# A change to a kernel

A Trainium2 kernel in raw Bass. Each change is traced through the code before it is run; then its result is given, and at the end why.

## The kernel

This version passes the check below. Parts that the changes do not touch are left out, as marked.

~~~python
import math
from collections import deque
from contextlib import ExitStack
import concourse.bass as bass
from concourse import mybir
class Item:
    def __init__(self, at, per, c, total):
        self.at, self.per, self.c, self.total = at, per, c, total
        self.index = c if at is None else at * per + c
    def of(self, ring, passes=0):
        slot = self.c % ring
        n = self.c // ring + passes * len(range(slot, self.total, ring))
# ... lines 13 to 17 left out
def run_steps(eng, per_turn, stages):
    def events(turn):
        found = []
        for order, (lag, stage, items, total, lo, hi) in enumerate(stages):
# ... lines 22 to 26 left out
    def run(turn, at):
        for _, order, i, _ in events(turn):
            lag, stage, items, total, lo, hi = stages[order]
# ... lines 30 to 33 left out
    first = min((s[0] + s[4]) // s[2] for s in stages)
    end = max(-(-(s[0] + s[5]) // s[2]) for s in stages)
    kinds = [([(p, o) for p, o, _, _ in events(t)], any(e[3] for e in events(t))) for t in range(first, end)]
    t = first
    while t < end:
# ... lines 39 to 41 left out
        if stretch >= 3 and t > 0:
            with eng.Fori(t, t + stretch) as at:
                run(t, at)
        else:
            for s in range(t, t + stretch):
                run(s, None)
        t += stretch
class Plan:
# ... lines 50 to 56 stand in the diff
            return n_nodes * (min(max(rank, 0.0), n_edges) / n_edges) ** 2
        def most(count):
# ... lines 59 to 105 stand in the diff
                n = min(4, self.tiles_of[i] - t)
                q = len(self.quads)
                self.quads.append((i, self.slot_of[i] + t, t, n))
                for u in range(n):
                    lo, hi = self.bands[self.slot_of[i] + t + u]
                    for b in range(lo // block, -(-hi // block)):
                        p0, p1 = (max(lo, b * block) - b * block) // slabs, (min(hi, (b + 1) * block) - b * block) // slabs
                        use.append((place[b], q, u, b, p0, p1 - p0))
        self.last_pair, self.first_use, self.last_use = [0] * len(self.quads), [blocks] * len(self.quads), [0] * len(self.quads)
        for m, (pos, q, u, b, p0, pw) in enumerate(sorted(use)):
            self.pairs.append((q, u, b, p0, pw))
            self.pairs_at[pos].append(m)
            self.last_pair[q] = m
# ... lines 119 to 134 stand in the diff
                self.runs[-1][2] += 1
            else:
                self.runs.append([i, b, 1])
        self.hots, self.hot_of, open_at = [], [], {}
        for m, (q, u, b, p0, pw) in enumerate(self.pairs):
            h = open_at.get((q, u))
            if h is not None and self.hots[h][3] + pw <= part:
                self.hot_of.append((h, self.hots[h][3]))
# ... lines 143 to 148 left out
class Count:
    def __init__(self):
        self.n = 0
    def up(self, by=1):
        self.n += by
        return self.n
def gnn_kernel(nc, x, src, dst, edge_attr, w0, b0, g0, be0, w1, b1, g1, be1, mw1, mb1, mw2, mb2, out):
    fp32, fp16, bf16, i32 = mybir.dt.float32, mybir.dt.float16, mybir.dt.bfloat16, mybir.dt.int32
# ... lines 157 to 160 left out
    ds = bass.ds
    N, D = x.shape
    E = src.shape[0]
    P, S = 128, 8
    BLOCK = P * S
# ... lines 166 to 168 left out
    U = 4
    GROUP = P * U
# ... lines 171 to 173 left out
    WIDE = D + 1
    SPARE = PADDED
    COLS = BLOCKS * S
    HALF = COLS // 2
    EPS = 1e-5
    HS = S // 2 * D
    HB = BLOCK // 2
# ... lines 181 to 184 left out
    BATCHES = -(-BLOCKS // 4)
    X_RING, Y_RING, HOTS, QUADS, ATTRS, ROWS_P = 10, 10, 6, 12, 5, 4
    HIGHS = 5
    CHUNK = 24
# ... lines 189 to 195 stand in the diff
    CHUNKS = [(t, min(CHUNK, TILES - t), S * max(hi - lo for lo, hi in plan.spans[t:t + CHUNK]))
              for t in range(0, TILES, CHUNK)]
    HOT_COLS = max(c for _, _, c in CHUNKS)
# ... lines 199 to 204 stand in the diff
    accum_d, accum_w = (nc.dram_tensor(n, (PADDED + GROUP, w), fp32, kind="Internal").ap()
                        for n, w in (("accum_d", D), ("accum_w", WIDE)))
# ... lines 207 to 212 stand in the diff
    def wide(t, w):
        return t[:, 0:S * w].rearrange("p (s d) -> p s d", s=S)
    def row(v):
        return v.rearrange("(a d) -> a d", a=1)
# ... lines 217 to 220 left out
    def groups(lag, stage):
        return (lag, stage, 4, GROUPS, 0, GROUPS)
    def behind(r, lead):
# ... lines 224 to 226 left out
        def blocks(d, stage, lo=0, hi=BLOCKS):
# ... lines 228 to 239 left out
    with ctx:
        held.append(ctx)
        def sb(name, shape, dt=fp32):
            return held[-1].enter_context(nc.sbuf_tensor(name, shape, dt))
        def sbs(name, n, shape, dt=fp32):
            return [sb(f"{name}{i}_", shape, dt) for i in range(n)]
        def sem(name):
            return held[-1].enter_context(nc.semaphore(name))
        def sems(name, n):
            return [sem(f"{name}{i}") for i in range(n)]
        in_band = sb("in_band", [1, 1], i32)
        ps = [ctx.enter_context(nc.psum_tensor(f"ps{i}", [P, 2, 512], fp32)) for i in range(4)]
# ... lines 252 to 257 stand in the diff
        applied, cols_done, scales_done, spread_done = (
# ... lines 259 to 265 stand in the diff
            held.append(fast)
            ident_f = sb("ident_f", [P, P])
# ... lines 268 to 285 left out
            with early:
                held.append(early)
                ones = sb("ones", [P, P])
                edge_rows, edge_rowsf = sb("edge_rows", [P, 4, P], i32), sb("edge_rowsf", [P, 4, P])
                base_node = sb("base_node", [P, TILES])
                e_part, e_high, e_low, e_rel = (
                    sb(n, [P, TILES], i32) for n in ("e_part", "e_high", "e_low", "e_rel"))
# ... lines 293 to 296 left out
                zeros_b = sb("zeros_b", [P, HALF], fp16)
# ... lines 298 to 305 stand in the diff
                fits, deg_sum = sb("fits", [P, 1]), sb("deg_sum", [P, 1])
# ... lines 307 to 311 left out
            z_f = sbs("z_f", 2, [P, BLOCK])
            attr_f = sbs("attr_f", ATTRS, [P, 4 * D])
# ... lines 314 to 317 left out
            quad_in, attr_in, out_stored = sems("quad_in", QUADS), sems("attr_in", ATTRS), sems("out_stored", Y_RING)
            self_done, summed_f, skip_done, messages, out_done, quad_split, high_done = (
                sem(n) for n in ("self_done", "summed_f", "skip_done", "messages", "out_done",
                                 "quad_split", "high_done"))
            kept = sems("kept", X_RING)
            x_shifted, gained_f = sem("x_shifted"), sem("gained_f")
            pair_done, hot_ready_f, evicted, projected, tanh_done, normed_f = (
                sem(n) for n in ("pair_done", "hot_ready_f", "evicted", "projected", "tanh_done", "normed_f"))
# ... lines 326 to 329 left out
        with general:
# ... lines 331 to 358 left out
            place = sb("place", [P, GROUP])
            before = sb("before", [P, U, GROUP], bf16)
# ... lines 361 to 389 left out
            mean2_b, mdiff_b, m2sum_b, mdiff2_b, var_b, rstd_b, ln_b_b = (
                sbs(n + "_b", 4, [P, S]) for n in ("mean2", "mdiff", "m2sum", "mdiff2", "var", "rstd", "ln_b"))
            edges_in, EDGES_IN_0 = lin_in, 16 * 3
            weights_in, WEIGHTS_IN_0 = fast_weights, 16 * 12
            spare_zeroed, SPARE_ZEROED_0 = dst_in, 16 * SUPERS
            consts_ready, CONSTS_READY_0 = deg_summed, 1
            fill, FILL_0 = counted, SUPERS
            ones_ready, ONES_READY_0 = root_known, 2
# ... lines 398 to 404 stand in the diff
            part_taken = sems("part_taken", 2)
            hot_used = sems("hot_used", 2)
# ... lines 407 to 415 stand in the diff
            d_ab = sem("d_ab")
# ... lines 417 to 430 left out
        def all_done(eng, ring_sems, total, passes, value):
            for j, s in enumerate(ring_sems):
                eng.wait_ge(s, value * passes * len(range(j, total, len(ring_sems))))
        def block_cols(i):
            return slice(i * S, (i + 1) * S)
        def slabs(t, w):
# ... lines 437 to 446 left out
        def stored_before(stage, n):
            blocks = sum(min(4, BLOCKS - 4 * m) for m in range(n % 3, BATCHES, 3))
# ... lines 449 to 464 left out
        def quad_landed(layer, q):
            slot, n = quad_slot(layer, q)
# ... lines 467 to 470 left out
        def high_free(eng, turn):
            if turn >= HIGHS:
                b_layer, b_q = divmod(turn - HIGHS, QUAD_N)
                eng.wait_ge(pair_done, b_layer * PAIRS + plan.last_pair[b_q] + 1)
        def hot_view(slot, pw):
            return hot[slot][:, 0:S * pw].rearrange("e (s p) -> e s p", p=pw)
        def prologue_sync(sp):
            sp.dma_start(edge_rows[:, 0:3, :], dst[0:WHOLE * P].rearrange("(g p e) -> p g e", p=P, e=P)).then_inc(lin_in, 16)
            sp.wait_ge(dve_part, TAIL_CLEARED)
            sp.dma_start(edge_rows[0:FULL - WHOLE, 3, :], dst[WHOLE * P:FULL * P].rearrange("(p e) -> p e", e=P)
                         ).then_inc(lin_in, 16)
            sp.dma_start(edge_rows[FULL - WHOLE:FULL - WHOLE + 1, 3, 0:E - FULL * P], row(dst[FULL * P:E])
                         ).then_inc(lin_in, 16)
            for tile, w, b in ((w0a_f, w0, b0), (mw2a_f, mw2, mb2)):
                sp.dma_start(tile[0:D, :], w).then_inc(fast_weights, 16)
                sp.dma_start(tile[D:D + 1, :], row(b)).then_inc(fast_weights, 16)
            sp.dma_start(w1s_f[:, :], w1).then_inc(fast_weights, 16)
            sp.dma_start(w1a_f[D + 2:D + 3, :], row(b1)).then_inc(fast_weights, 16)
            sp.dma_start(mw1s_f[:, :], mw1).then_inc(fast_weights, 16)
            for tile, v in ((mb1s_f, mb1), (g0c_f, g0)):
                sp.dma_start(tile[:, :], v.rearrange("(d a) -> d a", a=1)).then_inc(fast_weights, 16)
# ... lines 492 to 509 stand in the diff
                                 ).then_inc(stored[k // 4 % 3], 16)
# ... lines 511 to 514 left out
        def fast_sync(sp):
            for layer in range(2):
                table_written(sp, layer)
                w = (D + 1, D + 3)[layer]
                table, to, to_w = ((table0, table1, D + 3), (table1, table2, D + 2))[layer]
# ... lines 520 to 543 left out
                for i in range(-3, BLOCKS + lag):
# ... lines 545 to 552 left out
                    if k >= 0:
                        if layer == 0:
                            sp.wait_ge(applied, BLOCKS + k + 1)
                        sp.wait_ge(cols_done, (layer + 1) * BATCHES + k // 4 + 1)
# ... lines 557 to 562 stand in the diff
                    k = i + 3
                    if k >= 4:
# ... lines 565 to 567 left out
                    sp.dma_start(in_f[k % 4][:, 0:S * (D + 2)], rows(table2, plan.at[k])).then_inc(in_ready[k % 4], 16)
                for q in plan.quads_at[i + 2] if 0 <= i + 2 < BLOCKS else ():
# ... lines 570 to 580 stand in the diff
                    parts = parts_at(k)
                    sp.dma_start(rows(out, plan.at[k], parts),
                                 y_f[k % Y_RING][0:parts, :, :].rearrange("p s d -> p (s d)")
                                 ).then_inc(out_stored[k % Y_RING], 16)
# ... lines 585 to 590 stand in the diff
            pool.affine_select(out=ident_f[:, :], in_=ident_f[:, :], compare_op=ALU.not_equal, fill=1.0,
                               base=0, pattern=[[-1, P]], channel_multiplier=1).then_inc(pool_set, 1)
            t = 0
            while t < TILES:
                lo, first = plan.spans[t][0], t
                while t < TILES and plan.spans[t][0] == lo:
                    t += 1
                last = pool.memset(base_node[:, first:t], float(lo * BLOCK))
            last.then_inc(pool_set, 1)
            pool.memset(zeros_b[:, :], 0.0)
            pool.iota(count_p[:, :, :], [[1, P], [0, CHUNK]], base=0, channel_multiplier=0,
# ... lines 602 to 610 stand in the diff
            pool.memset(band_lo[:, :], 0.0)
            pool.memset(band_hi[:, :], 0.0).then_inc(pool_set, 1)
            pool.wait_ge(pool_set, SET_EMPTY)
            bands = sorted(plan.bands.items())
            first = len(bands) // 2
            def set_bands(some):
                for slot, (lo, hi) in some:
                    pool.memset(band_lo[:, slot:slot + 1], float(lo))
                    last = pool.memset(band_hi[:, slot:slot + 1], float(hi))
                if some[-1] == bands[-1]:
                    last.then_inc(pool_set, 1)
# ... lines 622 to 642 left out
        def spread(eng, i):
# ... lines 644 to 650 left out
        def vector_parts(dve):
            step = Count()
# ... lines 653 to 704 left out
            def small0(n, at):
# ... lines 706 to 711 left out
                at = step.up()
# ... lines 713 to 716 left out
                mean_read[id(stat_a[j])] = scales_done, n + 1
                yield True
# ... lines 719 to 727 stand in the diff
                dve.wait_ge(pe_part, TURNED_EDGES)
                dve.tensor_tensor(e_rel[:, :], ps[1][:, 0, 0:TILES], base_node[:, :], ALU.subtract).then_inc(v_step, 1)
                dve.wait_ge(v_step, step.up())
# ... lines 731 to 733 left out
                dve.wait_ge(v_step, step.up())
                dve.tensor_copy(part_h[:, :], e_part[:, :])
                dve.tensor_tensor(col_h[:, :], e_high[:, :], e_low[:, :], ALU.add).then_inc(v_step, 1)
                dve.wait_ge(v_step, step.up())
                dve.wait_ge(pool_set, SET_COUNTS)
# ... lines 739 to 747 left out
                for i, b, n in plan.runs:
                    h, c = divmod(b * S, HALF)
                    last = dve.tensor_scalar(deg_f[:, i * S:(i + n) * S], ps[0][:, h, c:c + n * S], 1.0, None, ALU.add)
                    if i + n in (16, BLOCKS):
                        last.then_inc(dve_part, 1)
            def roots(first, end, known):
# ... lines 754 to 756 left out
                dve.wait_ge(v_step, step.up())
                dve.tensor_tensor(sq_f[:, cols], recip_f[:, cols], recip_f[:, cols], ALU.mult).then_inc(v_step, 1)
                dve.wait_ge(v_step, step.up())
                dve.scalar_tensor_tensor(out=root_f[:, cols], in0=sq_f[:, cols], scalar=-0.5, in1=deg_f[:, cols],
                                         op0=ALU.mult, op1=ALU.mult).then_inc(v_step, 1)
                dve.wait_ge(v_step, step.up())
                dve.scalar_tensor_tensor(out=ds2[:, cols, 0], in0=root_f[:, cols], scalar=1.5, in1=recip_f[:, cols],
                                         op0=ALU.add, op1=ALU.mult).then_inc(v_step, 1)
                dve.wait_ge(v_step, step.up())
                dve.tensor_tensor(ds2[:, cols, 1], ds2[:, cols, 0], deg_f[:, cols], ALU.mult).then_inc(v_step, 1)
                dve.wait_ge(v_step, step.up())
# ... lines 768 to 777 stand in the diff
                dve.tensor_scalar(turn_w1[:, 0:1], g0c_f[:, :], -1.0, None, ALU.mult).then_inc(dve_part, 1)
            def take_w1():
                dve.wait_ge(pe_part, TURNED_W1)
# ... lines 781 to 789 stand in the diff
                dve.wait_ge(pe_part, TURNED_SRC)
                dve.tensor_copy(src_of[:, :], ps[1][:, 1, 0:SLOTS])
                dve.wait_ge(v_step, step.up())
                dve.wait_ge(pool_set, SET_BANDS)
                dve.tensor_tensor(above[:, :], dst_of[:, :], band_lo[:, :], ALU.is_ge)
                dve.tensor_tensor(within[:, :], dst_of[:, :], band_hi[:, :], ALU.is_lt).then_inc(v_step, 1)
                dve.wait_ge(v_step, step.up())
                dve.scalar_tensor_tensor(out=above[:, :], in0=above[:, :], scalar=1.0, in1=within[:, :], op0=ALU.mult,
# ... lines 798 to 807 stand in the diff
                    dve.wait_ge(x0_in[n % len(x0_in)], 16 * (n // len(x0_in) * 4 + len(range(4 * n, min(4 * n + 4, BLOCKS)))))
# ... lines 809 to 811 left out
                    if at:
                        waiting.append(small0(n, at))
# ... lines 814 to 816 left out
            def layers():
                def split_quad(layer, q):
                    n, w = plan.quads[q][3], (D + 1, D + 3, D + 2)[layer]
                    g, _ = quad_slot(layer, q)
# ... lines 821 to 837 left out
                def one_hots(layer, i):
                    for m in plan.pairs_at[i]:
                        h, begun = plan.hot_of[m]
                        if begun:
                            continue
                        q, u, first, pw = plan.hots[h]
                        slot, turn = hot_slot(layer, h)
# ... lines 845 to 928 left out
                def take_messages(i):
                    for q in plan.quads_at[i]:
                        n = plan.quads[q][3]
                        g, _ = quad_slot(2, q)
# ... lines 933 to 963 left out
                        skip(i)
# ... lines 965 to 976 stand in the diff
            act.activation(root_f[:, FIRST_COLS:COLS], deg_f[:, FIRST_COLS:COLS], ACT.Sqrt).then_inc(root_known, 1)
            act.activation(deg_copy[:, :], deg_f[:, :], ACT.Identity, accum_out=deg_sum[:, :]).then_inc(deg_summed, 1)
# ... lines 979 to 981 left out
            for i in range(BLOCKS):
                k, n = i % len(x0_f), i // 4
                to = row_slabs(i, D + 1)
# ... lines 985 to 992 left out
                act.activation(to[:, 0:ROWS_P, 0:D], x0_f[k][:, 0:ROWS_P, :], ACT.Relu).then_inc(applied, 1)
        def fast_scalar(act):
# ... lines 995 to 997 left out
            def evict(layer, i):
                w = (D + 1, D + 3, D)[layer]
                done = layer * BLOCKS + i
# ... lines 1001 to 1019 left out
            def scale_rows(i):
                n = i // 4
                to, y = row_slabs(i, D + 3), y_f[i % Y_RING]
# ... lines 1023 to 1079 left out
            def hide(i):
                for h in range(2):
# ... lines 1082 to 1084 left out
                    act.activation(hid_f[i % 2][0:D, h * HB:(h + 1) * HB], ps[2][0:D, h, :], ACT.Relu,
                                   bias=mb1s_f[:, :]).then_inc(hidden_done, 1)
# ... lines 1087 to 1097 left out
        def prologue_tensor(pe):
# ... lines 1099 to 1108 left out
            for m, (t0, n, c) in enumerate(CHUNKS):
# ... lines 1110 to 1112 left out
                for t in range(n):
                    b, e = plan.spans[t0 + t]
                    for h in range(2):
                        lo, hi = max(b * S, h * HALF), min(e * S, (h + 1) * HALF)
# ... lines 1117 to 1124 left out
            pe.wait_ge(counted, SUPERS)
            pe.matmul(ps[2][:, 0, 0:SUPERS], ones[:, :], counts[:, :], start=True, stop=True).then_inc(pe_part, 1)
            pe.wait_ge(dve_part, W1_READY)
            pe.matmul(ps[3][0:2, 0, 0:D], turn_w1[:, :], w1s_f[:, :], start=True, stop=True).then_inc(pe_part, 1)
            pe.wait_ge(dve_part, DST_READY)
            turn(dst_rowsf, 0)
            pe.wait_ge(dve_part, SRC_READY)
            turn(src_rowsf, 1)
# ... lines 1133 to 1138 stand in the diff
                acc = ps[(layer * BLOCKS + i) % 2]
                w = (D + 1, D + 3, D)[layer]
                if layer < 2:
                    earlier = layer * len(range(i % 4, BLOCKS, 4))
                    pe.wait_ge(in_ready[i % 4], 16 * (earlier + i // 4 + 1))
                    own = slabs(in_f[i % 4], w)
# ... lines 1145 to 1154 left out
            def gather_edges(layer, i):
                acc = ps[(layer * BLOCKS + i) % 2]
                w, wide_w = (D, D + 2, D)[layer], (D + 1, D + 3, D + 2)[layer]
                for m in plan.pairs_at[i]:
                    q, u, _, p0, pw = plan.pairs[m]
                    h_n, at = plan.hot_of[m]
                    slot, turn = hot_slot(layer, h_n)
# ... lines 1162 to 1172 left out
            def project(layer, i):
                w = (D + 1, D + 3)[layer]
                to = ps[2 + i % 2]
# ... lines 1176 to 1452 left out
        def general_vector(dve):
# ... lines 1454 to 1502 left out
            def variance(st, m2, md, ms, md2, va, step, src_t, var_ready, passes=0):
                def stage(it):
                    j, _ = it.of(4, passes)
                    s, done = step, 3 * (it.index + passes * BLOCKS)
# ... lines 1507 to 1519 left out
                    dve.scalar_tensor_tensor(out=va[j][:, :], in0=ms[j][:, :], scalar=1.0 / D, in1=md2[j][:, :],
                                             op0=ALU.mult, op1=ALU.add).then_inc(var_ready[j], 1)
# ... lines 1522 to 1536 left out
            def apply0(it):
                j, n = it.of(4)
                dve.wait_ge(c_ab[j], 2 * n + 2)
                for i in range(ROWS_V):
# ... lines 1541 to 1547 stand in the diff
            def one_round(r, lead):
                blocks, halves, at_step = behind(r, lead)
# ... lines 1550 to 1574 left out
                def take_rows(it):
# ... lines 1576 to 1876 left out
        block = ctx.enter_context(nc.Block())
# ... lines 1878 to 1908 left out
def kernel(**inputs):
# ... lines 1910 to 1914 left out
    for name in _INS:
        a = np.ascontiguousarray(inputs[name])
        arrays[f"in_{name}"] = a
        args.append(nc.dram_tensor(f"in_{name}", a.shape, mybir.dt.from_np(a.dtype), kind="ExternalInput").ap())
    x = inputs["x"]
    args.append(nc.dram_tensor("out_0", x.shape, mybir.dt.float32, kind="ExternalOutput").ap())
    gnn_kernel(nc, *args)
    return run_bass_kernel_spmd(nc, [arrays], core_ids=[0]).results[0]["out_0"]
~~~

## The check

Each version is built for the chip and then run in the instruction-level simulator with its race detector on. The run must end, and the outputs must be finite and agree with the reference within bounds. A version can fail by a data race, a semaphore race, a deadlock, NaN or inf, wrong values, a read of memory that it has not written, or a refusal by the build. The simulator fills memory that was never written with NaN and refuses most reads of bytes that still belong to an earlier tile.

## Change 1, to the kernel above

~~~diff
--- before.py
+++ after.py
@@ -50,7 +50,7 @@
     def __init__(self, n_nodes, n_edges, part, slabs):
         block = part * slabs
         blocks = -(-n_nodes // block)
-        z, spread = 4.5, 1500
+        z, heads, run, per, gap, far = 4.5, 7, 24, 4, 470.0, 1400.0
         def before(n):
             return n_edges * math.sqrt(min(n, n_nodes) / n_nodes)
         def node_of(rank):
@@ -59,47 +59,85 @@
             return ((z + math.sqrt(z * z + 4 * max(count + 2, 0))) / 2) ** 2
         def least(count):
             return ((-z + math.sqrt(z * z + 4 * max(count - 2, 0))) / 2) ** 2
-        supers, b = [], 0
-        while b < blocks:
-            e = b + 1
-            while e < blocks and before((e + 1) * block) - before(b * block) <= spread:
+        def share(rank, sign):
+            zz = 25.0
+            r = min(max(rank, 0), n_edges)
+            root = math.sqrt(max(zz * r * (1 - r / n_edges), 0.0) + zz * zz / 4)
+            return min(max((r + zz / 2 + sign * root) / (n_edges + zz), 0.0), 1.0)
+        self.spans = []
+        for first in range(0, n_edges, part):
+            lo = int(n_nodes * share(first - 2, -1) ** 2) // block
+            hi = min(n_nodes - 1, math.ceil(n_nodes * share(min(first + part, n_edges) + 2, 1) ** 2)) // block
+            self.spans.append((lo, hi + 1))
+        chains = [(b, b + 1) for b in range(heads)]
+        while chains[-1][1] < blocks:
+            b = e = chains[-1][1]
+            while e < blocks and (e == b or before(e * block) - before(b * block) < run * part):
                 e += 1
-            supers.append((b, e))
-            b = e
-        self.supers, self.tiles_of, self.slot_of, self.bands = supers, [], [], {}
+            chains.append((b, blocks if blocks - e < 4 else e))
+        self.pins, self.tiles_of, self.slot_of, self.bands, self.behind, self.chain_of = [], [], [], {}, [], []
+        self.supers_of = []
         slot = 0
-        for i, (b, e) in enumerate(supers):
+        for c, (b, e) in enumerate(chains):
             first, stop = b * block, min(e * block, n_nodes)
-            c = before(stop) - before(first)
-            t_n = math.ceil((c + z * math.sqrt(c) + 2) / part)
-            if slot // part != (slot + t_n - 1) // part:
-                slot = -(-slot // part) * part
-            self.tiles_of.append(t_n)
-            self.slot_of.append(slot)
-            for t in range(t_n):
-                if i + 1 < len(supers):
-                    lo = node_of(before(first) + least(part * t))
-                    hi = node_of(before(first) + most(part * t + part - 1)) + 1
-                else:
-                    behind = part * (t_n - t) - 1
-                    lo = node_of(n_edges - most(behind))
-                    hi = node_of(n_edges - least(behind - part + 1)) + 1
-                lo = max(first, int(lo) // (2 * slabs) * 2 * slabs)
-                hi = min(stop, -(-math.ceil(hi) // (2 * slabs)) * 2 * slabs)
-                self.bands[slot + t] = (lo, hi)
-            slot += t_n
+            r0, count = before(first), before(stop) - before(first)
+            step, tiles = (far, 3 * per) if e == b + 1 else (gap, per)
+            pins = [first]
+            while True:
+                n = round(node_of(r0 + len(pins) * step) / (2 * slabs)) * 2 * slabs
+                if before(n) - r0 > count - 0.55 * step:
+                    break
+                pins.append(n)
+            at = [before(n) - r0 for n in pins]
+            begin = [j * tiles for j in range(len(pins))]
+            end = max(begin[j] + math.ceil((count - at[j] + z * math.sqrt(count - at[j]) + 2) / part)
+                      for j in range(len(pins)))
+            begin.append(max(end, begin[-1] + 1))
+            pins.append(stop)
+            self.supers_of.append(list(range(len(self.pins), len(self.pins) + len(pins) - 1)))
+            for j in range(len(pins) - 1):
+                t_n = begin[j + 1] - begin[j]
+                if slot // part != (slot + t_n - 1) // part:
+                    slot = -(-slot // part) * part
+                self.pins.append(pins[j])
+                self.tiles_of.append(t_n)
+                self.slot_of.append(slot)
+                self.behind.append(begin[j] * part)
+                self.chain_of.append(c)
+                for t in range(begin[j], begin[j + 1]):
+                    lo = min(node_of(r0 + at[k] + least(part * (t - begin[k]))) for k in range(j + 1))
+                    hi = min(node_of(r0 + at[k] + most(part * (t - begin[k]) + part - 1)) + 1 for k in range(j + 1))
+                    hi = min(pins[j + 1], -(-math.ceil(hi) // (2 * slabs)) * 2 * slabs)
+                    lo = min(max(first, int(lo) // (2 * slabs) * 2 * slabs), hi - 2 * slabs)
+                    self.bands[slot + t - begin[j]] = (lo, hi)
+                slot += t_n
         self.slots = -(-slot // part) * part
-        self.order, self.at, left, tiles, done = [], [], list(range(len(supers))), 0, 0
+        self.near_end = []
+        for n, t_n in zip(self.pins, self.tiles_of):
+            left = n_edges - before(n)
+            self.near_end.append(left - z * math.sqrt(left) - 2 < part * t_n)
+        wide = part * part
+        self.looked, self.below = [], []
+        for n in self.pins:
+            groups = [(min(lo for lo, _ in some) * block, max(hi for _, hi in some) * block)
+                      for some in (self.spans[t:t + part] for t in range(0, len(self.spans), part))]
+            under = [g for g, (_, hi) in enumerate(groups) if hi <= n]
+            open_ = [g for g, (lo, hi) in enumerate(groups) if lo < n < hi]
+            g0, g1 = (min(open_), max(open_) + 1) if open_ else (len(under) - 1 if under else 0, len(under) if under else 1)
+            self.looked.append((g0, g1))
+            pads = len(groups) * wide - n_edges if g1 == len(groups) else 0
+            self.below.append(g0 * wide + (g1 - g0) * wide / 2 - pads)
+        self.order, self.at, left, tiles, done = [], [], list(range(len(chains))), 0, 0
         total = sum(self.tiles_of)
+        chain_tiles = [sum(self.tiles_of[i] for i in some) for some in self.supers_of]
         while left:
-            i = min(left, key=lambda i: (abs(tiles + self.tiles_of[i] - total * (
-                done + supers[i][1] - supers[i][0]) / blocks), i))
-            left.remove(i)
-            self.order.append(i)
-            tiles, done = tiles + self.tiles_of[i], done + supers[i][1] - supers[i][0]
-            self.at += range(*supers[i])
+            c = min(left, key=lambda c: (abs(tiles + chain_tiles[c] - total * (
+                done + chains[c][1] - chains[c][0]) / blocks), c))
+            left.remove(c)
+            self.order += self.supers_of[c]
+            tiles, done = tiles + chain_tiles[c], done + chains[c][1] - chains[c][0]
+            self.at += range(*chains[c])
         place = {b: i for i, b in enumerate(self.at)}
-        self.first_place = [place[b] for b, _ in supers]
         self.quads, self.pairs, self.pairs_at, use = [], [], [[] for _ in range(blocks)], []
         for i in self.order:
             for t in range(0, self.tiles_of[i], 4):
@@ -119,16 +157,6 @@
             self.first_use[q] = min(self.first_use[q], pos)
             self.last_use[q] = pos
         self.quads_at = [[q for q in range(len(self.quads)) if self.first_use[q] == pos] for pos in range(blocks)]
-        def share(rank, sign):
-            zz = 25.0
-            r = min(max(rank, 0), n_edges)
-            root = math.sqrt(max(zz * r * (1 - r / n_edges), 0.0) + zz * zz / 4)
-            return min(max((r + zz / 2 + sign * root) / (n_edges + zz), 0.0), 1.0)
-        self.spans = []
-        for first in range(0, n_edges, part):
-            lo = int(n_nodes * share(first - 2, -1) ** 2) // block
-            hi = min(n_nodes - 1, math.ceil(n_nodes * share(min(first + part, n_edges) + 2, 1) ** 2)) // block
-            self.spans.append((lo, hi + 1))
         self.runs = []
         for i, b in enumerate(self.at):
             if self.runs and self.runs[-1][1] + self.runs[-1][2] == b and b * slabs != -(-blocks // 2) * slabs and i != 16:
@@ -189,7 +217,7 @@
     assert TAIL_P * S == N - (BLOCKS - 1) * BLOCK and TAIL_E * U == E - (GROUPS - 1) * GROUP
     assert HALF <= 512 and U * WIDE <= 512
     plan = Plan(N, E, P, S)
-    SLOTS, SUPERS, PAIRS, QUAD_N = plan.slots, len(plan.supers), len(plan.pairs), len(plan.quads)
+    SLOTS, SUPERS, PAIRS, QUAD_N = plan.slots, len(plan.pins), len(plan.pairs), len(plan.quads)
     HOT_N = len(plan.hots)
     GROUPS4 = SLOTS // P
     TILES = len(plan.spans)
@@ -199,6 +227,7 @@
     WHOLE = E // P // P * P
     FULL = E // P
     FIRST_COLS = 16 * S
+    LAST_E, APART, EARLY = 2048, 1 << 17, 10
     assert GROUPS4 == 4 and WHOLE == 3 * P and BLOCKS % 2 == 0 and HALF % S == 0 and SUPERS <= 128 and all(plan.pairs_at) and plan.at.index(BLOCKS - 1) >= X_RING + Y_RING
     table_d, table_w = (nc.dram_tensor(n, (PADDED, w), fp32, kind="Internal").ap()
                         for n, w in (("table_d", D), ("table_w", WIDE)))
@@ -207,6 +236,8 @@
     tables, accums, widths = (table_d, table_w, table_d), (accum_d, accum_w, accum_d), (D, WIDE, D)
     table0, table1, table2 = (nc.dram_tensor(n, (PADDED, w), fp32, kind="Internal").ap()
                               for n, w in (("table0", D + 1), ("table1", D + 3), ("table2", D + 2)))
+    edges = nc.dram_tensor("edges", (2, 4 * P * P), i32, kind="Internal").ap()
+    last_attr = nc.dram_tensor("last_attr", (LAST_E + 2 * GROUP, D), fp32, kind="Internal").ap()
     skip = nc.dram_tensor("skip", (PADDED, D), fp32, kind="Internal").ap()
     def rows(t, blk, parts=P):
         return t[ds(blk * BLOCK, parts * S), :].rearrange("(p s) d -> p (s d)", s=S)
@@ -252,6 +283,7 @@
         ps_turn, ps_sum, ps_out = ps[0], ps[1], (ps[2], ps[3])
         lin_in, fast_weights, dst_in, src_in = sem("lin_in"), sem("fast_weights"), sem("dst_in"), sem("src_in")
         pool_set, pe_part, counted, deg_summed = sem("pool_set"), sem("pe_part"), sem("counted"), sem("deg_summed")
+        edges_kept, attr_kept = sem("edges_kept"), sem("attr_kept")
         dve_part, chunk_ready, chunk_used, root_known, v_step = (
             sem(n) for n in ("dve_part", "chunk_ready", "chunk_used", "root_known", "v_step"))
         stored, x0_in = sems("stored", 3), sems("x0_in", (X_RING + Y_RING) // 4)
@@ -259,7 +291,7 @@
             sem(n) for n in ("applied", "cols_done", "scales_done", "spread_done"))
         TAIL_CLEARED, CLEARED, EDGES_READY, DEG_FIRST, DEG_ALL, STARTS, W1_READY, DST_READY, SRC_READY, FITS, FLAGGED = (
             range(1, 12))
-        SET_ONES, SET_FILL, SET_IDENT, SET_BASES, SET_COUNTS, SET_RANKS, SET_EMPTY, SET_BANDS = range(1, 9)
+        SET_ONES, SET_FILL, SET_IDENT, SET_BASES, SET_COUNTS, SET_CUTS, SET_RANKS, SET_EMPTY, SET_BANDS = range(1, 10)
         TURNED_EDGES, DEG_COUNTED, RANKED, TURNED_W1, TURNED_DST, TURNED_SRC, FITS_SUMMED = range(1, 8)
         fast = ExitStack()
         with fast:
@@ -298,8 +330,14 @@
                 deg_f, root_f, recip_f, sq_f = (sb(n, [P, COLS]) for n in ("deg_f", "root_f", "recip_f", "sq_f"))
                 cuts, counts = sb("cuts", [P, SUPERS]), sb("counts", [P, SUPERS])
                 signs, deg_copy = sbs("signs", 2, [P, 4 * P]), sb("deg_copy", [P, COLS])
-                bound, rank_f = sb("bound", [1, SUPERS]), sb("rank_f", [1, SUPERS])
-                dst_rows, src_rows = sb("dst_rows", [P, GROUPS4, P], i32), sb("src_rows", [P, GROUPS4, P], i32)
+                rank_of, tiles_behind, start_lo, start_hi, rank_f, least_f, start_f, held_f, same_f, zero_row = (
+                    sb(n, [1, SUPERS]) for n in ("rank_of", "tiles_behind", "start_lo", "start_hi", "rank_f", "least_f", "start_f",
+                                                 "held_f", "same_f", "zero_row"))
+                same_n = sb("same_n", [1, 1])
+                src_edge, next_edge = sb("src_edge", [P, 4, P], i32), sb("next_edge", [P, 4, P], i32)
+                ahead, ahead_n = sb("ahead", [P, 4 * P]), sb("ahead_n", [P, 1])
+                no_attr = sb("no_attr", [P, 2 * U * D])
+                edge_got = sb("edge_got", [P, GROUPS4, 2, P], i32)
                 dst_rowsf, src_rowsf = sb("dst_rowsf", [P, GROUPS4, P]), sb("src_rowsf", [P, GROUPS4, P])
                 band_lo, band_hi = sb("band_lo", [P, SLOTS]), sb("band_hi", [P, SLOTS])
                 above, within = sb("above", [P, SLOTS]), sb("within", [P, SLOTS])
@@ -398,7 +436,7 @@
             index_ready, INDEX_READY_0 = chunk_ready, len(CHUNKS)
             index_step, INDEX_STEP_0 = applied, BLOCKS
             tail_clear, TAIL_CLEAR_0 = chunk_used, len(CHUNKS)
-            w1_ready, W1_READY_0 = src_in, 16 * SUPERS
+            w1_ready, W1_READY_0 = src_in, 16 * 6
             be0_w1, BE0_W1_0 = pe_part, FITS_SUMMED
             hot_ready = sems("hot_ready", 2)
             hot_part_ready = sems("hot_part_ready", 2)
@@ -407,9 +445,8 @@
             deg_ready, DEG_READY_0 = pool_set, SET_BANDS
             deg_root, DEG_ROOT_0 = dve_part, FLAGGED
             newton_step, NEWTON_STEP_0 = cols_done, BATCHES
-            dis_ready = sem("dis_ready")
-            begun = sem("begun")
-            sp_begun = sem("sp_begun")
+            dis_ready, DIS_READY_0 = attr_kept, 16 * 2
+            begun, sp_begun = edges_kept, edges_kept
             c_in, c_scaled, c_turned, c_evicted, c_mm = (
                 sems(n, 2) for n in ("c_in", "c_scaled", "c_turned", "c_evicted", "c_mm"))
             c_step, d_step = sem("c_step"), sem("d_step")
@@ -492,18 +529,35 @@
             sp.dma_start(turn_w1[:, 1:2], be0.rearrange("(d a) -> d a", a=1)).then_inc(fast_weights, 16)
             for tile, v in ((gain1_f, g1), (shift1_f, be1)):
                 sp.dma_start(tile[:, :], row(v).to_broadcast([P, D])).then_inc(fast_weights, 16)
+            for to, v in ((src_edge, src), (next_edge, dst)):
+                k = 1 if v is dst else 0
+                sp.dma_start(to[:, 0:3, :], v[k:k + WHOLE * P].rearrange("(g p e) -> p g e", p=P, e=P)).then_inc(src_in, 16)
+                sp.dma_start(to[0:FULL - WHOLE, 3, :], v[k + WHOLE * P:k + FULL * P].rearrange("(p e) -> p e", e=P)
+                             ).then_inc(src_in, 16)
+                sp.dma_start(to[FULL - WHOLE:FULL - WHOLE + 1, 3, 0:E - FULL * P - k], row(v[k + FULL * P:E])
+                             ).then_inc(src_in, 16)
+            sp.dma_start(last_attr[0:LAST_E, :], edge_attr[E - LAST_E:E, :]).then_inc(attr_kept, 16)
             ring0 = len(x0_f)
             for i in range(BLOCKS + ring0):
+                if i == 8:
+                    sp.wait_ge(lin_in, 16 * 3)
+                    sp.wait_ge(src_in, 16 * 6)
+                    for k, tile in enumerate((edge_rows, src_edge)):
+                        sp.dma_start(edges[k].rearrange("(g p e) -> p g e", p=P, e=P), tile[:, :, :]
+                                     ).then_inc(edges_kept, 16)
+                    sp.wait_ge(pool_set, SET_ONES)
+                    sp.dma_start(last_attr[LAST_E:LAST_E + 2 * GROUP, :].rearrange("(p u) d -> p (u d)", u=2 * U), no_attr[:, :]
+                                 ).then_inc(attr_kept, 16)
                 if i >= ring0:
                     k = i - ring0
                     if k == 0:
+                        sp.wait_ge(edges_kept, 16 * 2)
                         sp.wait_ge(dve_part, STARTS)
-                    if k < SUPERS:
-                        t_n, slot = plan.tiles_of[k], plan.slot_of[k]
-                        r = sp.value_load(starts[0:1, k:k + 1], min_val=0, max_val=E - P * t_n)
-                        for to, v, landed in ((dst_rows, dst, dst_in), (src_rows, src, src_in)):
-                            sp.dma_start(to[slot % P:slot % P + t_n, slot // P, :],
-                                         v[ds(r, P * t_n)].rearrange("(t e) -> t e", e=P)).then_inc(landed, 16)
+                    for j in range(2 * k, 2 * k + 2) if k < EARLY else range(k + EARLY, min(k + EARLY + 1, SUPERS)):
+                        t_n, slot = plan.tiles_of[j], plan.slot_of[j]
+                        r = sp.value_load(starts[0:1, j:j + 1], min_val=0, max_val=E)
+                        sp.dma_start(edge_got[slot % P:slot % P + t_n, slot // P, :, :],
+                                     edges[:, ds(r, P * t_n)].rearrange("k (t e) -> t k e", e=P)).then_inc(dst_in, 16)
                     sp.wait_ge(applied, k + 1)
                     sp.wait_ge(cols_done, k // 4 + 1)
                     sp.dma_start(rows(table0, plan.at[k]), row_slabs(k, D + 1).rearrange("p s d -> p (s d)")
@@ -557,6 +611,7 @@
                         sp.dma_start(rows(to, plan.at[k]), row_slabs(k, to_w).rearrange("p s d -> p (s d)")
                                      ).then_inc(stored[k // 4 % 3], 16)
             table_written(sp, 2)
+            sp.wait_ge(attr_kept, 16 * 2)
             r = None
             for i in range(-3, BLOCKS + 4):
                 if i + 3 < BLOCKS:
@@ -570,11 +625,16 @@
                     sup, _, t, n = plan.quads[q]
                     if q >= ATTRS:
                         sp.wait_ge(messages, q - ATTRS + 1)
-                    if t == 0:
-                        r = sp.value_load(starts[0:1, sup:sup + 1], min_val=0, max_val=E - P * plan.tiles_of[sup])
+                    if plan.near_end[sup]:
+                        if t == 0:
+                            r = sp.value_load(starts[0:1, sup:sup + 1], min_val=E - LAST_E, max_val=E)
+                        rows_at = last_attr[ds(r + (t * P - E + LAST_E), n * P), :]
+                    else:
+                        if t == 0:
+                            r = sp.value_load(starts[0:1, sup:sup + 1], min_val=0, max_val=E - P * plan.tiles_of[sup])
+                        rows_at = edge_attr[ds(r + t * P, n * P), :]
                     sp.dma_start(attr_f[q % ATTRS][:, 0:n * D].rearrange("p (u d) -> p u d", u=n),
-                                 edge_attr[ds(r + t * P, n * P), :].rearrange("(u p) d -> p u d", p=P)
-                                 ).then_inc(attr_in[q % ATTRS], 16)
+                                 rows_at.rearrange("(u p) d -> p u d", p=P)).then_inc(attr_in[q % ATTRS], 16)
                 if i - 4 >= 0:
                     k = i - 4
                     sp.wait_ge(out_done, k + 1)
@@ -585,6 +645,7 @@
             for j in range(Y_RING):
                 sp.wait_ge(out_stored[j], 16 * len(range(j, BLOCKS, Y_RING)))
         def prologue_pool(pool):
+            pool.memset(no_attr[:, :], 0.0)
             pool.memset(ones[:, :], 1.0).then_inc(pool_set, 1)
             pool.memset(ident_f[:, :], 0.0).then_inc(pool_set, 1)
             pool.wait_ge(pool_set, SET_FILL)
@@ -602,9 +663,16 @@
                       allow_small_or_imprecise_dtypes=True)
             pool.iota(count_c[:, :, :], [[1, HOT_COLS], [0, CHUNK]], base=0, channel_multiplier=0,
                       allow_small_or_imprecise_dtypes=True).then_inc(pool_set, 1)
-            for i, (t_n, (b, _)) in enumerate(zip(plan.tiles_of, plan.supers)):
-                pool.memset(cuts[:, i:i + 1], 0.5 - b * BLOCK)
-                last = pool.memset(bound[:, i:i + 1], float(E - P * t_n))
+            for i, n in enumerate(plan.pins):
+                last = pool.memset(cuts[:, i:i + 1], 0.5 - n)
+            last.then_inc(pool_set, 1)
+            pool.memset(zero_row[:, :], 0.0)
+            for i, t_n in enumerate(plan.tiles_of):
+                off = plan.behind[i] + plan.chain_of[i] * APART
+                pool.memset(rank_of[:, i:i + 1], plan.below[i] - off)
+                pool.memset(tiles_behind[:, i:i + 1], float(off))
+                pool.memset(start_lo[:, i:i + 1], float(E - LAST_E if plan.near_end[i] else 0))
+                last = pool.memset(start_hi[:, i:i + 1], float(E if plan.near_end[i] else E - P * t_n))
             last.then_inc(pool_set, 1)
             pool.iota(node_at[:, :, :], [[1, S], [S, P]], base=0, channel_multiplier=0,
                       allow_small_or_imprecise_dtypes=True)
@@ -719,9 +787,11 @@
                 batch_free(0, n)
                 dve.tensor_copy(batch_rows(n, D + 1)[:, 0:c, D], ds2[:, cols, 1]).then_inc(cols_done, 1)
             def degrees():
-                dve.memset(edge_rows[:, 3, :], -1).then_inc(dve_part, 1)
-                dve.memset(dst_rows[:, :, :], -1)
-                dve.memset(src_rows[:, :, :], 0).then_inc(dve_part, 1)
+                dve.memset(edge_rows[:, 3, :], -1)
+                dve.memset(src_edge[:, 3, :], 0)
+                dve.memset(next_edge[:, 3, :], N).then_inc(dve_part, 1)
+                dve.memset(edge_got[:, :, 0, :], -1)
+                dve.memset(edge_got[:, :, 1, :], 0).then_inc(dve_part, 1)
                 dve.wait_ge(lin_in, 16 * 3)
                 dve.tensor_copy(edge_rowsf[:, :, :], edge_rows[:, :, :]).then_inc(dve_part, 1)
                 dve.wait_ge(pool_set, SET_BASES)
@@ -768,10 +838,25 @@
             def find_starts():
                 dve.wait_ge(pe_part, RANKED)
                 dve.wait_ge(pool_set, SET_RANKS)
-                dve.tensor_scalar(rank_f[:, :], ps[2][0:1, 0, 0:SUPERS], -0.5, float(E - 2 * P * P), ALU.mult, ALU.add
-                                  ).then_inc(v_step, 1)
+                dve.scalar_tensor_tensor(out=rank_f[:, :], in0=ps[2][0:1, 0, 0:SUPERS], scalar=-0.5, in1=rank_of[:, :],
+                                         op0=ALU.mult, op1=ALU.add).then_inc(v_step, 1)
                 dve.wait_ge(v_step, step.up())
-                dve.tensor_tensor(starts[:, :], rank_f[:, :], bound[:, :], ALU.min).then_inc(dve_part, 1)
+                dve.tensor_tensor_scan(least_f[:, :], zero_row[:, :], rank_f[:, :], float(1 << 23), ALU.add, ALU.min
+                                       ).then_inc(v_step, 1)
+                dve.wait_ge(v_step, step.up())
+                dve.tensor_tensor(start_f[:, :], least_f[:, :], tiles_behind[:, :], ALU.add).then_inc(v_step, 1)
+                dve.wait_ge(v_step, step.up())
+                dve.tensor_tensor(held_f[:, :], start_f[:, :], start_lo[:, :], ALU.max).then_inc(v_step, 1)
+                dve.wait_ge(v_step, step.up())
+                dve.tensor_tensor(held_f[:, :], held_f[:, :], start_hi[:, :], ALU.min).then_inc(v_step, 1)
+                dve.wait_ge(v_step, step.up())
+                dve.tensor_copy(starts[:, :], held_f[:, :]).then_inc(dve_part, 1)
+                dve.scalar_tensor_tensor(out=same_f[:, :], in0=held_f[:, :], scalar=0.0, in1=start_f[:, :], op0=ALU.add,
+                                         op1=ALU.is_equal, accum_out=same_n[:, :])
+                dve.wait_ge(src_in, 16 * 6)
+                dve.scalar_tensor_tensor(out=ahead[:, :], in0=edge_rows[:, :, :].rearrange("p g e -> p (g e)"), scalar=0.0,
+                                         in1=next_edge[:, :, :].rearrange("p g e -> p (g e)"), op0=ALU.add,
+                                         op1=ALU.is_le, accum_out=ahead_n[:, :])
             def gain_w1():
                 dve.wait_ge(fast_weights, 16 * 12)
                 dve.tensor_scalar(w1a_f[0:D, :], w1s_f[:, :], g0c_f[:, :], None, ALU.mult)
@@ -781,9 +866,8 @@
                 dve.tensor_copy(w1a_f[D:D + 2, :], ps[3][0:2, 0, 0:D])
             def take_rows():
                 dve.wait_ge(dst_in, 16 * SUPERS)
-                dve.tensor_copy(dst_rowsf[:, :, :], dst_rows[:, :, :]).then_inc(dve_part, 1)
-                dve.wait_ge(src_in, 16 * SUPERS)
-                dve.tensor_copy(src_rowsf[:, :, :], src_rows[:, :, :]).then_inc(dve_part, 1)
+                dve.tensor_copy(dst_rowsf[:, :, :], edge_got[:, :, 0, :]).then_inc(dve_part, 1)
+                dve.tensor_copy(src_rowsf[:, :, :], edge_got[:, :, 1, :]).then_inc(dve_part, 1)
             def take_edges():
                 dve.wait_ge(pe_part, TURNED_DST)
                 dve.tensor_copy(dst_of[:, :], ps[1][:, 0, 0:SLOTS]).then_inc(v_step, 1)
@@ -798,10 +882,10 @@
                                          op1=ALU.mult, accum_out=fits[:, :]).then_inc(dve_part, 1)
             def raise_flag():
                 dve.wait_ge(pe_part, FITS_SUMMED)
-                dve.tensor_scalar(in_band[:, :], ps[2][0:1, 1, 0:1], float(2 * E + P * COLS), None, ALU.is_equal
+                dve.tensor_scalar(in_band[:, :], ps[2][0:1, 1, 0:1], float(2 * E + P * COLS + SUPERS + 4 * P * P), None, ALU.is_equal
                                   ).then_inc(dve_part, 1)
             asides = {1: lambda: roots(0, FIRST_COLS, 1), 2: find_starts, 7: lambda: roots(FIRST_COLS, COLS, 2),
-                      16: gain_w1, 20: take_w1, 62: take_rows, 66: take_edges, 72: raise_flag}
+                      16: gain_w1, 20: take_w1, 90: take_rows, 93: take_edges, 96: raise_flag}
             def first_pass():
                 for i in range(BLOCKS):
                     k, n = i % len(x0_f), i // 4
@@ -965,12 +1049,12 @@
             return degrees, first_pass, layers
         def prologue_scalar(act):
             act.wait_ge(lin_in, 16 * 3)
-            act.wait_ge(pool_set, SET_RANKS)
-            for i in range(SUPERS):
+            act.wait_ge(pool_set, SET_CUTS)
+            for i, (g0, g1) in enumerate(plan.looked):
                 if i >= 2:
                     act.wait_ge(counted, i - 1)
-                act.activation(signs[i % 2][:, :], edge_rows[:, :, :].rearrange("p g e -> p (g e)"), ACT.Sign,
-                               bias=cuts[:, i:i + 1], accum_out=counts[:, i:i + 1]).then_inc(counted, 1)
+                act.activation(signs[i % 2][:, 0:(g1 - g0) * P], edge_rows[:, g0:g1, :].rearrange("p g e -> p (g e)"),
+                               ACT.Sign, bias=cuts[:, i:i + 1], accum_out=counts[:, i:i + 1]).then_inc(counted, 1)
             act.wait_ge(dve_part, DEG_FIRST)
             act.activation(root_f[:, 0:FIRST_COLS], deg_f[:, 0:FIRST_COLS], ACT.Sqrt).then_inc(root_known, 1)
             act.wait_ge(dve_part, DEG_ALL)
@@ -1133,6 +1217,8 @@
             pe.wait_ge(deg_summed, 1)
             pe.matmul(ps[2][0:1, 1, 0:1], deg_sum[:, :], ones[:, 0:1], start=True, stop=False)
             pe.wait_ge(dve_part, FITS)
+            pe.matmul(ps[2][0:1, 1, 0:1], same_n[:, :], ones[0:1, 0:1], start=False, stop=False)
+            pe.matmul(ps[2][0:1, 1, 0:1], ahead_n[:, :], ones[:, 0:1], start=False, stop=False)
             pe.matmul(ps[2][0:1, 1, 0:1], fits[:, :], ones[:, 0:1], start=False, stop=True).then_inc(pe_part, 1)
         def fast_tensor(pe):
             def gather_own(layer, i):
@@ -1541,7 +1627,7 @@
                     last = dve.tensor_scalar(tanhs[j][:, i, :], x_ring[it.of(8)[0]][:, i, :], ln_a[j][:, i:i + 1],
                                              ln_b[j][:, i:i + 1], ALU.mult, ALU.add)
                 last.then_inc(c_tanh[j], 1)
-            dve.wait_ge(dis_ready, 1)
+            dve.wait_ge(dis_ready, DIS_READY_0 + 1)
             run_steps(dve, 8, [first_blocks(2, scales0), first_blocks(0, stats0), first_blocks(2, apply0)])
             def copy_scaled(to, of):
                 return dve.tensor_scalar(to, of, 1.0, None, ALU.mult)
~~~

### Trace

1. The diff in order, without judgement.
 - `Plan`: supers become chains of pins. It sets `spans`, `pins`, `behind`, `chain_of`, `near_end`, `looked`, `below`, `bands`, `order` and `at`.
 - `SUPERS`, `LAST_E`, `APART`, `EARLY`; DRAM `edges` and `last_attr`; semaphores `edges_kept` and `attr_kept`; `SET_CUTS`.
 - Early SBUF: ten `[1, SUPERS]` rows, `same_n`, `src_edge`, `next_edge`, `ahead`, `ahead_n`, `no_attr`, `edge_got`.
 - `W1_READY_0` becomes 96; `dis_ready` shares `attr_kept`; `begun` and `sp_begun` share `edges_kept`.
 - Sync: loads of `src_edge` and `next_edge`, copies to DRAM, new `edge_got` loads, `rows_at`.
 - Pool: `no_attr`, cuts and rank rows.
 - Vector: `degrees`, `find_starts`, `take_rows`, the flag constant, asides at 90, 93 and 96.
 - Scalar: `looked`. Tensor: two more accumulating matmuls. General: wait `DIS_READY_0 + 1`.

2. Sizes. E and N are not printed. The asserts (`WHOLE == 3 * P`, `HALF <= 512`, aside 96 inside BLOCKS) fit N = 100000 and E = 50000, used here as a working example: BLOCKS 98, E tail 80. Chain 0 has count 5060 and step 1400, with pins at ranks 0, 1400, 2800 and 4200. The six other heads get one pin each. From block 7 the chains end at 11, 16, 22, 29, 36, 44, 53, 63, 74, 85 and 98, with 7 pins each. SUPERS = 4 + 6 + 77 = 87, under 128. Tiles are 44 + 74 for the heads and about 29 for each of eleven chains, near 437; padded, 512 slots, so `GROUPS4 == 4` holds.

3. Does the load loop reach every super? For k = 0..9 it gives j = 0..19; k = 10 gives 20; k = 76 gives 86; later ranges are empty. That is 87 DMAs, so `dst_in` ends at 16*87, which `take_rows` and `SPARE_ZEROED_0` expect.

4. Can aside 90 deadlock? `take_rows` at block 90 needs sync at k = 76, where the previous trip waited for `applied` 76 and `cols_done` 19, blocks 72 to 75. Vector has passed those blocks by 90, subject to the small lag of `waiting`. No cycle appears. At 62 sync would have been short of the last supers, so the move to 90 is consistent.

5. Initial bytes. `src_edge[:, 3]` and `next_edge[:, 3]` are memset before the `TAIL_CLEARED` increment, and sync waits for it before any tail load. `next_edge` starts at dst[1]; its last row takes 79 elements and N stays after them, so the last real edge compares true, and padding compares -1 <= N. `ahead_n` sums to 4*P*P. Each load adds 16 three times for two tiles: 96, matching `src_in` waits and `W1_READY_0`.

6. `edges`: sync waits `lin_in` 48 and `src_in` 96, stores both planes, and waits `edges_kept` 32 before the first dynamic read. A start may be E = 50000 for the last super only; 50000 + 640 < 65536. `[t, 2, 128]` matches `"k (t e) -> t k e"`. `edge_got` is cleared before `STARTS`, by vector order.

7. `near_end`: in the last chain (count about 3352) pin 6 has about 531 left and 5 tiles, and 531 - 104 - 2 < 640, true; pin 5 has about 1002 - 142 - 2 = 858 against 512, false. Offset at most 2048 + 640 <= 3072. The 1024 spare rows match 128 partitions by 8. `sp.wait_ge(attr_kept, 16 * 2)` precedes the reads. Closed.

8. Ranks. The sign sum over looked groups is total - 2c, so -0.5 times it plus total/2 is c, and c plus `g0*wide`, less pads, is the rank. `signs[i % 2]` and `edge_rows[:, g0:g1]` have equal widths. `APART` = 131072 exceeds any rank, so the running minimum starts anew per chain; 17*131072 stays below 2^23. Each vector read of a just-written row follows a `v_step` wait; `same_f` reads `held_f` and `start_f`, both waited for. The flag total stays below 2^24, exact in fp32, which the Trainium skill's page on VectorE gives as its integer bound.

9. Pool counts: ones 1, fill 2, ident 3, bases 4, counts 5, cuts 6, ranks 7, empty 8, bands 9. These match `range(1, 10)`. `no_attr` is memset just ahead of `ones`; the GPSIMD reference says a core begins an instruction after its share of the previous one, and the increment needs all eight cores, so `SET_ONES` covers it.

10. PE group: start on `deg_sum`, then `same_n`, `ahead_n` and `fits` with start False, all in bank 1 of ps[2] at one column. `FITS` comes from a later vector instruction than both accumulators. Closed by `pe.wait_ge(dve_part, FITS)`.

11. Is the `no_attr` read ordered before its bytes are reused? It lies in `early`, whose space is freed for later tensors. Its DMA increments `attr_kept`, awaited only after `table_written(sp, 2)` in the fast path. Layers 0 and 1 could write overlaid bytes without that wait. The Trainium skill's DMA page says a later descriptor's completion on one engine and queue guarantees earlier ones have finished reading, and the table0 stores come later on the same sync queue, which helps when the engines match: both sides are 128-partition transfers using 16 engines. Whether any layer 0 or 1 tensor reaches `no_attr`, far along the early list, is in left-out lines. Open, but not shown.

12. `begun` and `sp_begun` have no base although `edges_kept` already stands at 32. Their uses are left out. A wait for a small value there would be met early, in the general path only. Not decidable from the printed lines.

13. `dis_ready`: 32 from two DMAs and then one more; the wait for 33 needs all three. Closed.

14. Weighing: the counts, bounds and flag sum agree, and the tight load schedule closes at aside 90. The riskiest new access is the dynamic `last_attr` read, closed by its bound and the `attr_kept` wait. What remains is the reuse of `no_attr` bytes and the shared `begun`, neither established. The forecast is a pass, with a data race as the leading alternative.

Verdict before the run: it passes the check (chance of passing: 62 in 100).

### Result

The version passed the check. It also gave the right result on a Trainium2 chip.

## Why change 1 passed

A near version deadlocked:

~~~text
DeadlockException: Deadlock detected!
simulate(): machine quiescent with 61 timeline(s) still parked — deadlock:
  core 0 I-16020: parked on SemWait { wait: SyncWait { sync_type: semaphore, id: 102, ant_name: Some("dst_in"), wait_mode: sem_ge_imm, wait_value: Some(2784), wait_reg: None }, receive_overhead_ns: 7 }
  core 0 I-1799: parked on SemWait { wait: SyncWait { sync_type: semaphore, id: 123, ant_name: Some("applied"), wait_mode: sem_ge_imm, wait_value: Some(81), wait_reg: None }, receive_overhead_ns: 0 }
[cut]
~~~

From that version to this one (the hunks that bear on the fault; 3 others are left out):

~~~diff
--- before.py
+++ after.py
@@ -228,5 +228,5 @@
     FULL = E // P
     FIRST_COLS = 16 * S
-    LAST_E, APART = 2048, 1 << 17
+    LAST_E, APART, EARLY = 2048, 1 << 17, 10
     assert GROUPS4 == 4 and WHOLE == 3 * P and BLOCKS % 2 == 0 and HALF % S == 0 and SUPERS <= 128 and all(plan.pairs_at) and plan.at.index(BLOCKS - 1) >= X_RING + Y_RING
     table_d, table_w = (nc.dram_tensor(n, (PADDED, w), fp32, kind="Internal").ap()
@@ -554,10 +554,9 @@
                         sp.wait_ge(edges_kept, 16 * 2)
                         sp.wait_ge(dve_part, STARTS)
-                    if k < SUPERS:
-                        t_n, slot = plan.tiles_of[k], plan.slot_of[k]
-                        r = sp.value_load(starts[0:1, k:k + 1], min_val=0, max_val=E)
-                        for to, n in ((dst_rows, 0), (src_rows, 1)):
-                            sp.dma_start(to[slot % P:slot % P + t_n, slot // P, :],
-                                         edges[n, ds(r, P * t_n)].rearrange("(t e) -> t e", e=P)).then_inc(dst_in, 16)
+                    for j in range(2 * k, 2 * k + 2) if k < EARLY else range(k + EARLY, min(k + EARLY + 1, SUPERS)):
+                        t_n, slot = plan.tiles_of[j], plan.slot_of[j]
+                        r = sp.value_load(starts[0:1, j:j + 1], min_val=0, max_val=E)
+                        sp.dma_start(edge_got[slot % P:slot % P + t_n, slot // P, :, :],
+                                     edges[:, ds(r, P * t_n)].rearrange("k (t e) -> t k e", e=P)).then_inc(dst_in, 16)
                     sp.wait_ge(applied, k + 1)
                     sp.wait_ge(cols_done, k // 4 + 1)
@@ -867,7 +866,7 @@
                 dve.tensor_copy(w1a_f[D:D + 2, :], ps[3][0:2, 0, 0:D])
             def take_rows():
-                dve.wait_ge(dst_in, 16 * 2 * SUPERS)
-                dve.tensor_copy(dst_rowsf[:, :, :], dst_rows[:, :, :]).then_inc(dve_part, 1)
-                dve.tensor_copy(src_rowsf[:, :, :], src_rows[:, :, :]).then_inc(dve_part, 1)
+                dve.wait_ge(dst_in, 16 * SUPERS)
+                dve.tensor_copy(dst_rowsf[:, :, :], edge_got[:, :, 0, :]).then_inc(dve_part, 1)
+                dve.tensor_copy(src_rowsf[:, :, :], edge_got[:, :, 1, :]).then_inc(dve_part, 1)
             def take_edges():
                 dve.wait_ge(pe_part, TURNED_DST)
@@ -887,5 +886,5 @@
                                   ).then_inc(dve_part, 1)
             asides = {1: lambda: roots(0, FIRST_COLS, 1), 2: find_starts, 7: lambda: roots(FIRST_COLS, COLS, 2),
-                      16: gain_w1, 20: take_w1, 84: take_rows, 88: take_edges, 93: raise_flag}
+                      16: gain_w1, 20: take_w1, 90: take_rows, 93: take_edges, 96: raise_flag}
             def first_pass():
                 for i in range(BLOCKS):
~~~

The easiest place to break is a cycle inside the first pass. Vector stops in `take_rows` until every `edge_got` load has landed, while sync issues those loads between waits on `applied` and `cols_done`, and Vector's own batches raise `cols_done`.

The near version shows the cycle. Its message parks a wait for `dst_in` at 2784 = 16 * 2 * 87, so SUPERS is 87; this is `take_rows`, run there at block 84. The other named wait is `applied` at 81, likely sync's `sp.wait_ge(applied, k + 1)` at k = 80. One super per trip puts super 86 at k = 86, after a wait for `applied` 86. Vector held at 84 had let `applied` reach only 80, so supers 81 to 86 were never loaded.

This version breaks the cycle with `range(2 * k, 2 * k + 2) if k < EARLY else range(k + EARLY, min(k + EARLY + 1, SUPERS))`. Super 86 is issued at k = 76, behind `applied` 76 and `cols_done` 19. `90: take_rows` also lets Vector go six blocks further first. One DMA per super keeps `16 * SUPERS` right.

The rule comes from the code: whatever a wait needs must be issued behind no progress that the waiting engine still owes. Whether either edit alone suffices was not run.

The trace in hindsight. The forecast was right. Steps 3 and 4 decided it: 87 loads, the last at k = 76, behind `applied` 76 and `cols_done` 19, with Vector at block 90. Step 2's worked 87 is confirmed by 2784 / 32. Step 4 left "the small lag of `waiting`" unsized; the near run shows `applied` at 80 with Vector at 84, above the 76 needed. Step 11 rested on left-out allocation; the pass shows no reported race on `no_attr` in that run. Step 12 rested on left-out uses of `begun`; whether the run took the general path is not shown, so that doubt stays open.

To carry over. When loads are issued inside a loop paced by a consumer's progress and that consumer later waits for all of them, find the trip that issues the last load and compare the progress it requires with what the consumer, lag included, has released at its wait.
